# A change to a kernel

A Trainium2 kernel in raw Bass. Each change is traced through the code before it is run; then its result is given, and at the end why.

## The inputs

From the reference program:

~~~python
kernel_name = 'mk_cond_resid_d2_seqx_r2_a4591e'
_drawn_inputs = setup_inputs
def setup_inputs(seed: int=0):
    np.random.seed(seed)
    _w = jnp.asarray
    def _rec_inputs():
        import jax
        import jax.numpy as jnp
        _rk = jax.random.key(seed)
        x = -7.109e-05 + 0.9999 * jax.random.normal(jax.random.fold_in(_rk, 1), (8, 512, 2048), jnp.float32)
        _lenS = 512 - jax.random.randint(jax.random.fold_in(_rk, 7), (8,), 0, max(1, 512 // 4) + 1, jnp.int32)
        _lenS2 = 512 - jax.random.randint(jax.random.fold_in(_rk, 8), (8,), 0, max(1, 512 // 4) + 1, jnp.int32)
        itok_B_0_15 = jax.random.randint(jax.random.fold_in(_rk, 11), (8,), 0, 16, jnp.int32)
        itok_B_9_3973 = jax.random.randint(jax.random.fold_in(_rk, 12), (8,), 9, 1987, jnp.int32)
        return (x, itok_B_0_15, itok_B_9_3973)
    x, itok_B_0_15, itok_B_9_3973 = _rec_inputs()
    def _L0_cond_setup():
        import jax, jax.numpy as jnp
        import numpy as np
        MAX_LORAS = 16
        IN, OUT = (2048, 2048)
        B, S = (8, 1024)
        key = jax.random.key(seed)
        k1, k2, k3 = jax.random.split(key, 3)
        x = jax.random.normal(k1, (B, S, IN), dtype=jnp.float32)
        adapter_ids = jax.random.randint(k2, (B,), 0, MAX_LORAS)
        weight = jax.random.normal(k3, (MAX_LORAS, OUT, IN), dtype=jnp.float32) * 0.02
        return {'x': x, 'adapter_ids': adapter_ids, 'weight': weight}
    _L0_cond_all = _L0_cond_setup()
    _L0_cond_in = {k: v for k, v in _L0_cond_all.items() if k in ('weight',)}
    del _L0_cond_all
    def _L1_cond_setup():
        import jax, jax.numpy as jnp
        import numpy as np
        from jax import lax
        B, E, T = (32, 256, 2048)
        K = 5
        PAD = (K - 1) // 2
        key = jax.random.key(seed)
        k1, k2, k3 = jax.random.split(key, 3)
        x = jax.random.normal(k1, (B, E, T), dtype=jnp.float32)
        length = jax.random.randint(k2, (B,), 1, T + 1, dtype=jnp.int64)
        conv_w = jax.random.normal(k3, (1, 1, K), dtype=jnp.float32) * (1.0 / np.sqrt(K))
        return {'x': x, 'length': length, 'conv_w': conv_w}
    _L1_cond_all = _L1_cond_setup()
    _L1_cond_in = {k: v for k, v in _L1_cond_all.items() if k in ('conv_w',)}
    del _L1_cond_all
    return {'x': x, 'itok_B_0_15': itok_B_0_15, 'itok_B_9_3973': itok_B_9_3973, 'L0_cond_weight': _L0_cond_in['weight'], 'L1_cond_conv_w': _L1_cond_in['conv_w']}
def setup_inputs(seed=0):
    import zlib
    import numpy as np
    out = dict(_drawn_inputs(seed))
    spreads = {}
    factors = {'L1_cond_conv_w': 4.09}
    for name, (base, spread) in spreads.items():
        noise = np.random.default_rng([zlib.crc32(name.encode()), seed]).standard_normal(out[name].shape)
        drawn = base * np.exp(spread * noise) if base else spread * noise
        out[name] = jnp.asarray(drawn.astype(out[name].dtype))
    for name, factor in factors.items():
        out[name] = (out[name] * factor).astype(out[name].dtype)
    return out
~~~

## The kernel

This version passes the check below.

~~~python
from contextlib import ExitStack
import concourse.bass as bass
from concourse import mybir
ALU = mybir.AluOpType
ACT = mybir.ActivationFunctionType
AX_X = mybir.AxisListType.X
F32 = mybir.dt.float32
F32R = mybir.dt.float32r
BF16 = mybir.dt.bfloat16
I32 = mybir.dt.int32
P = 128
BLK = 32
QUADS = P // BLK
ROWS = 512
HALF = 256
ORDER = [("C", 0, 0), ("C", 0, 1), ("C", 0, 2), ("C", 0, 3), ("P", 2, 0), ("P", 2, 1),
         ("P", 1, 0), ("P", 1, 1), ("P", 5, 0), ("P", 5, 1), ("C", 1, 0), ("P", 6, 0), ("P", 6, 1),
         ("C", 1, 1), ("P", 3, 0), ("P", 3, 1), ("P", 7, 0), ("P", 7, 1), ("C", 1, 2), ("C", 1, 3),
         ("P", 4, 0), ("P", 4, 1)]
UNITS = len(ORDER)
UNIT = {u: i for i, u in enumerate(ORDER)}
RING = 3
ON_DVE = [("P", 1, 0), ("P", 1, 1), ("P", 5, 0), ("P", 5, 1)]
BETA, CL, GAMMA, EPS = range(4)
READS = ["cl21", "s1", "e1", "g11", "s2", "s3", "e12", "cl22", "b21"]
AREA = {2: (0, 1), 1: (2, 3), 5: (4, 5), 6: (7, 6), 3: (8, 9), 7: (10, 11), 4: (12, 13)}
A11, A12, A21, A22 = 4, 5, 6, 7
S1, S2, S3, S4 = 8, 6, 11, 9
X_HI = [("u", 0), ("u", 1), ("u", 2), ("u", 3), ("P", 2), ("P", 1), ("P", 4), ("P", 5), ("P", 6), ("P", 3), ("P", 7)]
X_LO_POOL = [("P", 2), ("P", 1), ("P", 4)]
X_LO_DVE = [("u", 0), ("u", 1), ("u", 2), ("u", 3), ("P", 5), ("P", 6), ("P", 3), ("P", 7)]
S_ORDER = [S1, S3, S2, S4]
S_NAMES = ["S1", "S3", "S2", "S4"]
def lora_gate_program(nc, x, adapter_ids, lengths, weight, conv_w, out):
    B, S, D = x.shape
    ADAPTERS, OUT_DIM, _ = weight.shape
    TAPS = conv_w.shape[-1]
    PAD = (TAPS - 1) // 2
    assert S == ROWS and OUT_DIM == D and D == 4 * ROWS
    CHUNKS = OUT_DIM // ROWS
    ST = S // P
    PAIRS = CHUNKS // 2
    N = B * PAIRS
    PAIR_COLS = 2 * ROWS
    ZS = 4
    RAWS = 6
    LOAD_INC = 16 * QUADS
    SETUP_STEPS = 12 + 2 * (CHUNKS - 1) + 1 + 2 * (TAPS - 1)
    x_v = x.rearrange("n (z c b) (q g i) -> n z g q b c i", z=ZS, b=BLK, q=QUADS, g=2)
    w_v = weight.rearrange("a (m z c b) (q g i) -> a m z g q b c i", m=CHUNKS, z=ZS, b=BLK, q=QUADS, g=2)
    res_v = x.rearrange("n (h t p) (r j) -> n r h p t j", h=2, p=P, r=PAIRS)
    out_v = out.rearrange("n (h t p) (r j) -> n r h p t j", h=2, p=P, r=PAIRS)
    pieces = []
    for z in range(ZS):
        pieces += [("x", 0, 1, z), ("w", 0, 0, 1, z)]
    pieces += [("x", 0, 0, z) for z in range(ZS)] + [("w", 0, 0, 0, z) for z in range(ZS)]
    for n in range(N):
        pieces += [("w", n, 1, 0, z) for z in range(ZS)]
        pieces += [("w", n, 1, 1, z) for z in range(ZS)]
        if n + 1 < N:
            if n % PAIRS == PAIRS - 1:
                pieces += [("x", n // PAIRS + 1, 1, z) for z in range(ZS)]
                pieces += [("x", n // PAIRS + 1, 0, z) for z in range(ZS)]
            pieces += [("w", n + 1, 0, 0, z) for z in range(ZS)]
            pieces += [("w", n + 1, 0, 1, z) for z in range(ZS)]
    HEAD = 14
    PIECE = {name: s for s, name in enumerate(pieces)}
    def turns(*name):
        return PIECE[name] + 1
    def unit(n, u):
        return UNITS * n + UNIT[u]
    def used(n, u):
        return unit(n, u) + 1
    def dve_los(n, u):
        return len(ON_DVE) * n + ON_DVE.index(u) + 1
    def pool_los(n, u):
        before = sum(v not in ON_DVE for v in ORDER[:UNIT[u] + 1])
        return (UNITS - len(ON_DVE)) * n + before
    def reads(n, name):
        return len(READS) * n + READS.index(name) + 1
    def x_his(b, what):
        return len(X_HI) * b + X_HI.index(what) + 1
    def x_los_pool(b, what):
        return len(X_LO_POOL) * b + X_LO_POOL.index(what) + 1
    def x_los_dve(b, what):
        return len(X_LO_DVE) * b + X_LO_DVE.index(what) + 1
    def sums_made(b, name):
        return len(S_NAMES) * b + S_NAMES.index(name) + 1
    T_ORDER = [(1, 0), (1, 1), (2, 0), (2, 1), (3, 0), (3, 1), (4, 0), (4, 1)]
    def ts_made(n, r, v):
        return len(T_ORDER) * n + T_ORDER.index((r, v)) + 1
    def row_sums(b):
        return 12 * (b + 1)
    with ExitStack() as ctx:
        def sb(name, shape, dt=F32):
            return ctx.enter_context(nc.sbuf_tensor(name, shape, dt))
        def sem(name):
            return ctx.enter_context(nc.semaphore(name))
        with nc.sbuf_tensor("xs32", [P, 14, 4, HALF], F32) as xs32:
            pass
        xs = sb("xs", [P, 14, 4, HALF], F32R)
        xc_hi = sb("xc_hi", [P, 8, ROWS], F32R)
        xc_lo = sb("xc_lo", [P, 8, ROWS], F32R)
        ring_hi = sb("ring_hi", [P, RING, 2 * ROWS], F32R)
        ring_lo = sb("ring_lo", [P, RING, 2 * ROWS], F32R)
        wblk = sb("wblk", [P, 4, 4, ROWS])
        wcl = sb("wcl", [P, 8, ROWS])
        raw = [sb(f"raw{i}", [P, ZS, HALF]) for i in range(RAWS)]
        x1 = sb("x1", [P, ST, D])
        column = sb("column", [P, ROWS])
        junk = sb("junk", [P, 4, HALF], BF16)
        band = sb("band", [P, 3, P])
        ids = sb("ids", [1, B], I32)
        len_i = sb("len_i", [P, B], I32)
        len_f = sb("len_f", [P, B])
        len_rel = sb("len_rel", [P, B])
        len_inv = sb("len_inv", [P, B])
        weigh = sb("weigh", [P, B, CHUNKS])
        start_f = sb("start_f", [P, B])
        start_i = sb("start_i", [P, B], I32)
        taps = sb("taps", [P, TAPS])
        part = sb("part", [P, ST, CHUNKS])
        weighed = sb("weighed", [P, ST, CHUNKS])
        mean = sb("mean", [P, ST + 2])
        gate = sb("gate", [P, ST])
        gate1 = sb("gate1", [P, ST])
        psum = ctx.enter_context(nc.psum_tensor("psum", [P, 4, 2, ROWS], F32))
        consts_loaded = sem("consts_loaded")
        ids_loaded = sem("ids_loaded")
        iota_ready = sem("iota_ready")
        setup_steps = sem("setup_steps")
        raw_loaded = [sem(f"raw_loaded{i}") for i in range(RAWS)]
        turned = sem("turned")
        t_made = sem("t_made")
        s_made = sem("s_made")
        hi_ready = sem("hi_ready")
        lo_pool = sem("lo_pool")
        lo_dve = sem("lo_dve")
        x_hi_ready = sem("x_hi_ready")
        x_lo_pool = sem("x_lo_pool")
        x_lo_dve = sem("x_lo_dve")
        unit_used = sem("unit_used")
        acc_read = sem("acc_read")
        residual_loaded = [[sem(f"residual_loaded{p}{h}") for h in range(2)] for p in range(PAIRS)]
        row_summed = sem("row_summed")
        masked_summed = sem("masked_summed")
        weighed_ready = sem("weighed_ready")
        mean_ready = sem("mean_ready")
        conv_ready = sem("conv_ready")
        gate_read = sem("gate_read")
        gate_ready = sem("gate_ready")
        scaled = sem("scaled")
        stored = [[sem(f"stored{p}{h}") for h in range(2)] for p in range(PAIRS)]
        block = ctx.enter_context(nc.Block())
        def area32(a):
            return xs32[:, a].rearrange("p j r -> p (j r)")
        def area(a):
            return xs[:, a].rearrange("p j r -> p (j r)")
        def x_staged(u):
            return area32(u)
        def chunk_cols(n, c):
            m = PAIRS * (n % PAIRS) + c
            return slice(m * ROWS, (m + 1) * ROWS)
        def wblk_half(slot, v):
            return wblk[:, slot, 2 * v:2 * v + 2, :].rearrange("p j o -> p (j o)")
        SLOT_OF = {2: 1, 1: 0, 5: 0, 6: 0, 3: 3, 7: 2, 4: 3}
        def unit_source(u):
            if u[0] == "C":
                return wcl[:, 2 * u[2]:2 * u[2] + 2, :].rearrange("p k o -> p (k o)")
            return wblk_half(SLOT_OF[u[1]], u[2])
        @block.sync
        def _(sp):
            sp.dma_start(ids[:, :], adapter_ids.rearrange("(a n) -> a n", a=1)).then_inc(ids_loaded, 16)
            def load(name, source):
                s = PIECE[name]
                if s >= RAWS:
                    sp.wait_ge(turned, s - RAWS + 1)
                for q in range(QUADS // 2 if s < HEAD else QUADS):
                    sp.dma_start(raw[s % RAWS][BLK * q:BLK * (q + 1)],
                                 source[:, q].rearrange("n b c i -> (n b) c i")).then_inc(raw_loaded[s % RAWS], 16)
            def load_x(b, g, z):
                load(("x", b, g, z), x_v[bass.ds(b, 1), z, g])
            def load_w(n, c, g, z, adapter):
                load(("w", n, c, g, z), w_v[bass.ds(adapter, 1), PAIRS * (n % PAIRS) + c, z, g])
            def load_residual(b, p):
                if b == 0 and p == 1:
                    sp.wait_ge(setup_steps, SETUP_STEPS)
                for h in (1, 0):
                    if b > 0:
                        sp.wait_ge(stored[p][h], b * 16)
                    sp.dma_start(x1[:, 2 * h:2 * h + 2, p * PAIR_COLS:(p + 1) * PAIR_COLS],
                                 res_v[bass.ds(b, 1), p, h].rearrange("n p t j -> (n p) t j")
                                 ).then_inc(residual_loaded[p][h], 16)
            def adapter_of(b):
                return sp.value_load(ids[0:1, b:b + 1], min_val=0, max_val=ADAPTERS - 1)
            load_x(0, 1, 0)
            sp.wait_ge(ids_loaded, 16)
            adapter = adapter_of(0)
            load_w(0, 0, 1, 0, adapter)
            for z in range(1, ZS):
                load_x(0, 1, z)
                load_w(0, 0, 1, z, adapter)
            for z in range(ZS):
                load_x(0, 0, z)
            for z in range(ZS):
                load_w(0, 0, 0, z, adapter)
            for n in range(N):
                b, p = n // PAIRS, n % PAIRS
                for g in range(2):
                    for z in range(ZS):
                        load_w(n, 1, g, z, adapter)
                if p == 0:
                    load_residual(b, 0)
                if p == PAIRS - 1 and n + 1 < N:
                    for g in (1, 0):
                        for z in range(ZS):
                            load_x(b + 1, g, z)
                    adapter = adapter_of(b + 1)
                if n + 1 < N:
                    for z in range(ZS):
                        load_w(n + 1, 0, 0, z, adapter)
                if p == 0:
                    load_residual(b, 1)
                if n + 1 < N:
                    for z in range(ZS):
                        load_w(n + 1, 0, 1, z, adapter)
            for p in range(PAIRS):
                for h in range(2):
                    sp.wait_ge(stored[p][h], B * 16)
        @block.vector
        def _(dve):
            step = [0]
            def chain(ins):
                step[0] += 1
                ins.then_inc(setup_steps, 1)
                dve.wait_ge(setup_steps, step[0])
            def prepare_lengths():
                dve.wait_ge(consts_loaded, 32)
                chain(nc.vector.memset(mean[:, :], 0.0))
                chain(nc.vector.memset(weigh[:, :, :], 0.0))
                chain(nc.vector.tensor_copy(len_f[:, :], len_i[:, :]))
                chain(nc.vector.reciprocal(len_inv[:, :], len_f[:, :]))
                chain(nc.vector.tensor_scalar(start_f[:, :], len_f[:, :], float(ROWS), float(ROWS),
                                              ALU.is_gt, ALU.mult))
                for m in range(2, CHUNKS):
                    chain(nc.vector.tensor_scalar(len_rel[:, :], len_f[:, :], float(m * ROWS), float(ROWS),
                                                  ALU.is_gt, ALU.mult))
                    chain(nc.vector.tensor_tensor(start_f[:, :], start_f[:, :], len_rel[:, :], ALU.add))
                chain(nc.vector.tensor_tensor(len_rel[:, :], len_f[:, :], start_f[:, :], ALU.subtract))
                chain(nc.vector.tensor_copy(start_i[:, :], start_f[:, :]))
                for m in range(CHUNKS - 1):
                    chain(nc.vector.tensor_scalar(weigh[:, :, m], len_f[:, :], float((m + 1) * ROWS), None,
                                                  ALU.is_gt))
                    chain(nc.vector.tensor_tensor(weigh[:, :, m], weigh[:, :, m], len_inv[:, :], ALU.mult))
                chain(nc.vector.tensor_copy(weigh[:, :, CHUNKS - 1], len_inv[:, :]))
            def prepare_band():
                term = junk[:, 0:3, :].bitcast(F32)
                distance = x1[:, 0, PAIR_COLS:PAIR_COLS + 3 * P].rearrange("p (n m) -> p n m", n=3)
                dve.wait_ge(iota_ready, 2)
                chain(nc.vector.tensor_scalar(band[:, :, :], distance, 0.0, taps[:, 0:1],
                                              ALU.is_equal, ALU.mult))
                for j in range(1, TAPS):
                    chain(nc.vector.tensor_scalar(term, distance, float(j), taps[:, j:j + 1],
                                                  ALU.is_equal, ALU.mult))
                    chain(nc.vector.tensor_tensor(band[:, :, :], band[:, :, :], term, ALU.add))
            def turn(name, to):
                s = PIECE[name]
                dve.wait_ge(raw_loaded[s % RAWS], LOAD_INC * (s // RAWS + 1))
                nc.vector.transpose(to.rearrange("p t (c b) -> p t c b", b=BLK),
                                    raw[s % RAWS][:, :, :].rearrange("p c (t i) -> p t c i", i=BLK)
                                    ).then_inc(turned, 1)
            def turn_blocks(n, c):
                if n > 0 or c == 1:
                    if c == 0:
                        dve.wait_ge(lo_pool, pool_los(n - 1, ("P", 6, 1)))
                    elif n > 0:
                        dve.wait_ge(lo_pool, pool_los(n - 1, ("P", 4, 1)))
                    if n > 0:
                        dve.wait_ge(t_made, ts_made(n - 1, 4, 1))
                for z in range(ZS):
                    turn(("w", n, c, 0, z),
                         wblk[:, 2 * c:2 * c + 2].rearrange("p s j o -> p (s j) o")[:, :, z * P:(z + 1) * P])
            def turn_plain(n, c):
                if c == 1:
                    dve.wait_ge(lo_pool, pool_los(n, ("C", 0, 3)))
                elif n > 0:
                    dve.wait_ge(lo_pool, pool_los(n - 1, ("C", 1, 3)))
                for z in range(ZS):
                    turn(("w", n, c, 1, z), wcl[:, :, z * P:(z + 1) * P])
            def turn_plain_x(b, z):
                if b > 0:
                    dve.wait_ge(unit_used, used(PAIRS * b - 1, ("P", 1, 1)))
                turn(("x", b, 1, z), xs32[:, 0:4].rearrange("p a j r -> p (a j r)").rearrange(
                    "p (k r) -> p k r", r=ROWS)[:, :, z * P:(z + 1) * P])
            def turn_block_x(b, z):
                if b > 0:
                    dve.wait_ge(unit_used, used(PAIRS * b - 1, ("P", 6, 1) if z >= ZS // 2 else ("P", 5, 1)))
                rows = slice(z % 2 * P, (z % 2 + 1) * P)
                at = A21 if z >= ZS // 2 else A11
                turn(("x", b, 0, z), xs32[:, at:at + 2].rearrange("p a j r -> p (a j) r")[:, :, rows])
            def lo_plain_x(b, u):
                dve.wait_ge(x_hi_ready, x_his(b, ("u", u)))
                ks = slice(2 * u, 2 * u + 2)
                nc.vector.tensor_tensor(xc_lo[:, ks, :].rearrange("p k r -> p (k r)"), x_staged(u),
                                        xc_hi[:, ks, :].rearrange("p k r -> p (k r)").bitcast(F32),
                                        ALU.subtract).then_inc(x_lo_dve, 1)
            def lo_x(b, r, source):
                hi, lo = AREA[r]
                dve.wait_ge(x_hi_ready, x_his(b, ("P", r)))
                nc.vector.tensor_tensor(area(lo), area32(source), area(hi).bitcast(F32),
                                        ALU.subtract).then_inc(x_lo_dve, 1)
            def sum_x(b, name, a, c, op):
                to = S_ORDER[S_NAMES.index(name)]
                nc.vector.tensor_tensor(area32(to), area32(a), area32(c), op).then_inc(s_made, 1)
            def make_s1(b):
                if b > 0:
                    dve.wait_ge(unit_used, used(PAIRS * b - 1, ("P", 3, 1)))
                dve.wait_ge(turned, turns("x", b, 0, ZS - 1))
                sum_x(b, "S1", A21, A22, ALU.add)
            def make_s234(b):
                if b > 0:
                    dve.wait_ge(unit_used, used(PAIRS * b - 1, ("P", 7, 1)))
                sum_x(b, "S3", A11, A21, ALU.subtract)
                dve.wait_ge(s_made, sums_made(b, "S3"))
                sum_x(b, "S2", S1, A11, ALU.subtract)
                dve.wait_ge(s_made, sums_made(b, "S2"))
                sum_x(b, "S4", A12, S2, ALU.subtract)
            def lo_w(n, u):
                g = unit(n, u)
                dve.wait_ge(hi_ready, g + 1)
                nc.vector.tensor_tensor(ring_lo[:, g % RING, :], unit_source(u),
                                        ring_hi[:, g % RING, :].bitcast(F32), ALU.subtract).then_inc(lo_dve, 1)
            def make_t(n, r, v):
                to, a, c = {1: (0, 2, 0), 2: (0, 3, 0), 3: (2, 3, 2), 4: (3, 1, 0)}[r]
                nc.vector.tensor_tensor(wblk_half(to, v), wblk_half(a, v), wblk_half(c, v),
                                        ALU.subtract).then_inc(t_made, 1)
            def make_t1(n, v):
                dve.wait_ge(turned, turns("w", n, 1, 0, ZS - 1))
                dve.wait_ge(lo_dve, dve_los(n, ("P", 1, v)))
                make_t(n, 1, v)
            def make_t2(n, v):
                dve.wait_ge(lo_dve, dve_los(n, ("P", 5, v)))
                make_t(n, 2, v)
            def make_t3(n, v):
                dve.wait_ge(t_made, ts_made(n, 1, v))
                make_t(n, 3, v)
            def make_t4(n, v):
                dve.wait_ge(lo_pool, pool_los(n, ("P", 3, v)))
                dve.wait_ge(t_made, ts_made(n, 3, v))
                make_t(n, 4, v)
            def add(n, name, acc, h, c, after=None):
                p = n % PAIRS
                dve.wait_ge(residual_loaded[p][h], (n // PAIRS + 1) * 16)
                if after is not None:
                    dve.wait_ge(acc_read, reads(n, after))
                part_of = x1[:, 2 * h:2 * h + 2, chunk_cols(n, c)]
                nc.vector.tensor_tensor(part_of, psum[:, acc], part_of, ALU.add).then_inc(acc_read, 1)
            def add_cl21(n):
                dve.wait_ge(unit_used, used(n, ("C", 0, 3)))
                add(n, "cl21", CL, 1, 0)
            def add_g11(n):
                dve.wait_ge(unit_used, used(n, ("P", 2, 1)))
                add(n, "g11", GAMMA, 0, 0, "s1")
            def add_s1(n):
                dve.wait_ge(unit_used, used(n, ("P", 1, 1)))
                add(n, "s1", BETA, 0, 0)
            def add_e1(n):
                dve.wait_ge(unit_used, used(n, ("P", 5, 1)))
                add(n, "e1", EPS, 1, 1)
            def add_s2(n):
                dve.wait_ge(unit_used, used(n, ("P", 6, 1)))
                add(n, "s2", BETA, 0, 1)
            def add_s3(n):
                dve.wait_ge(unit_used, used(n, ("P", 7, 1)))
                add(n, "s3", BETA, 1, 1, "e1")
            def add_e12(n):
                dve.wait_ge(unit_used, used(n, ("C", 1, 3)))
                add(n, "e12", EPS, 0, 1, "s2")
            def add_cl22(n):
                dve.wait_ge(unit_used, used(n, ("C", 1, 3)))
                add(n, "cl22", CL, 1, 1, "s3")
            def add_b21(n):
                dve.wait_ge(unit_used, used(n, ("P", 4, 1)))
                add(n, "b21", BETA, 1, 0, "cl21")
            def masked_sums(b, tiles, after):
                n = PAIRS * b + PAIRS - 1
                first = dve.value_load(start_i[0:1, b:b + 1], min_val=0, max_val=D - ROWS)
                dve.wait_ge(acc_read, reads(n, after))
                for t in tiles:
                    done = ST * b + t
                    if done > 0:
                        dve.wait_ge(masked_summed, done)
                    nc.vector.scalar_tensor_tensor(
                        out=junk[:, 0:2, :].rearrange("p a r -> p (a r)"),
                        in0=column[:, :], scalar=len_rel[:, b:b + 1],
                        in1=x1[:, t, bass.ds(first, ROWS)], op0=ALU.is_lt, op1=ALU.mult,
                        accum_out=part[:, t, CHUNKS - 1:CHUNKS]).then_inc(masked_summed, 1)
            def row_means(b):
                dve.wait_ge(row_summed, row_sums(b))
                dve.wait_ge(masked_summed, ST * (b + 1))
                nc.vector.tensor_tensor(weighed[:, :, :], part[:, :, :],
                                        weigh[:, b:b + 1, :].to_broadcast([P, ST, CHUNKS]),
                                        ALU.mult).then_inc(weighed_ready, 1)
                dve.wait_ge(weighed_ready, b + 1)
                nc.vector.tensor_reduce(mean[:, 1:ST + 1], weighed[:, :, :], AX_X, ALU.add).then_inc(mean_ready, 1)
            def finish_pair(n):
                add_b21(n)
                if n % PAIRS == PAIRS - 1:
                    b = n // PAIRS
                    masked_sums(b, range(2, ST), "b21")
                    row_means(b)
            for z in range(ZS):
                turn_plain_x(0, z)
                turn(("w", 0, 0, 1, z), wcl[:, :, z * P:(z + 1) * P])
            lo_plain_x(0, 0)
            for z in range(ZS):
                turn_block_x(0, z)
                if z < ZS - 1:
                    lo_plain_x(0, z + 1)
            make_s1(0)
            make_s234(0)
            turn_blocks(0, 0)
            for n in range(N):
                b, p = n // PAIRS, n % PAIRS
                ahead = p == PAIRS - 1 and n + 1 < N
                if n > 0:
                    finish_pair(n - 1)
                turn_blocks(n, 1)
                if p == 0:
                    if b > 0:
                        lo_plain_x(b, 3)
                        make_s234(b)
                turn_plain(n, 1)
                if p == 0:
                    dve.wait_ge(x_lo_pool, x_los_pool(b, ("P", 2)))
                    dve.wait_ge(s_made, sums_made(b, "S4"))
                    lo_x(b, 5, S1)
                add_cl21(n)
                lo_w(n, ("P", 1, 0))
                make_t1(n, 0)
                lo_w(n, ("P", 1, 1))
                make_t1(n, 1)
                lo_w(n, ("P", 5, 0))
                make_t2(n, 0)
                lo_w(n, ("P", 5, 1))
                add_s1(n)
                make_t2(n, 1)
                add_e1(n)
                if p == 0:
                    lo_x(b, 6, S2)
                make_t3(n, 0)
                make_t3(n, 1)
                add_g11(n)
                if p == 0:
                    lo_x(b, 3, S4)
                    lo_x(b, 7, S3)
                if n == 0:
                    prepare_lengths()
                    prepare_band()
                if ahead:
                    for z in range(ZS):
                        turn_plain_x(b + 1, z)
                    for z in range(ZS // 2):
                        turn_block_x(b + 1, z)
                add_s2(n)
                if ahead:
                    for z in range(ZS // 2, ZS):
                        turn_block_x(b + 1, z)
                make_t4(n, 0)
                make_t4(n, 1)
                if ahead:
                    lo_plain_x(b + 1, 0)
                    lo_plain_x(b + 1, 1)
                    make_s1(b + 1)
                if n + 1 < N:
                    turn_blocks(n + 1, 0)
                add_s3(n)
                if n + 1 < N:
                    turn_plain(n + 1, 0)
                add_e12(n)
                add_cl22(n)
                if p == PAIRS - 1:
                    masked_sums(b, range(2), "e12")
                if ahead:
                    lo_plain_x(b + 1, 2)
            finish_pair(N - 1)
            assert step[0] == SETUP_STEPS
        @block.scalar
        def _(act):
            def load_head(name, source):
                s = PIECE[name]
                if s >= RAWS:
                    act.wait_ge(turned, s - RAWS + 1)
                for q in range(QUADS // 2, QUADS):
                    act.dma_start(raw[s % RAWS][BLK * q:BLK * (q + 1)],
                                  source[:, q].rearrange("n b c i -> (n b) c i")).then_inc(raw_loaded[s % RAWS], 16)
            def round_w(n, u):
                g = unit(n, u)
                if g >= RING:
                    act.wait_ge(unit_used, g - RING + 1)
                if u[0] == "C":
                    act.wait_ge(turned, turns("w", n, u[1], 1, ZS - 1))
                elif u[1] in (1, 2):
                    act.wait_ge(turned, turns("w", n, 0, 0, ZS - 1))
                elif u[1] == 3:
                    act.wait_ge(turned, turns("w", n, 1, 0, ZS - 1))
                else:
                    act.wait_ge(t_made, ts_made(n, {5: 1, 6: 2, 7: 3, 4: 4}[u[1]], u[2]))
                nc.scalar.copy(ring_hi[:, g % RING, :], unit_source(u)).then_inc(hi_ready, 1)
            def round_plain_x(b, u):
                if b > 0:
                    act.wait_ge(unit_used, used(PAIRS * b - 1, ("C", 1, u)))
                act.wait_ge(turned, turns("x", b, 1, ZS - 1))
                nc.scalar.copy(xc_hi[:, 2 * u:2 * u + 2, :].rearrange("p k r -> p (k r)"), x_staged(u)
                               ).then_inc(x_hi_ready, 1)
            def round_x(r, source):
                nc.scalar.copy(area(AREA[r][0]), area32(source)).then_inc(x_hi_ready, 1)
            def round_x2(b):
                act.wait_ge(x_lo_dve, x_los_dve(b, ("u", 0)))
                act.wait_ge(turned, turns("x", b, 0, ZS - 1))
                round_x(2, A12)
            def round_x1(b):
                act.wait_ge(x_lo_dve, x_los_dve(b, ("u", 2)))
                round_x(1, A11)
            def round_x4(b):
                if b > 0:
                    act.wait_ge(unit_used, used(PAIRS * b - 1, ("P", 4, 1)))
                round_x(4, A22)
            def round_x5(b):
                act.wait_ge(s_made, sums_made(b, "S2"))
                act.wait_ge(x_lo_pool, x_los_pool(b, ("P", 1)))
                round_x(5, S1)
            def round_x6(b):
                act.wait_ge(x_lo_pool, x_los_pool(b, ("P", 4)))
                act.wait_ge(s_made, sums_made(b, "S2"))
                round_x(6, S2)
            def round_x3(b):
                act.wait_ge(s_made, sums_made(b, "S4"))
                act.wait_ge(x_lo_dve, x_los_dve(b, ("P", 5)))
                round_x(3, S4)
            def round_x7(b):
                act.wait_ge(s_made, sums_made(b, "S3"))
                round_x(7, S3)
            summed = [0]
            def row_sum(n, c, h, after):
                m = PAIRS * (n % PAIRS) + c
                if m == CHUNKS - 1:
                    return
                act.wait_ge(acc_read, reads(n, after))
                for t in range(2 * h, 2 * h + 2):
                    if summed[0] > 0:
                        act.wait_ge(row_summed, summed[0])
                    nc.scalar.activation(junk[:, 2:4, :].rearrange("p a r -> p (a r)"),
                                         x1[:, t, chunk_cols(n, c)], ACT.Copy,
                                         accum_out=part[:, t, m:m + 1]).then_inc(row_summed, 1)
                    summed[0] += 1
            def open_gate(b):
                act.wait_ge(conv_ready, b + 1)
                nc.scalar.activation(gate[:, :], psum[:, EPS, 0, 0:ST], ACT.Sigmoid).then_inc(gate_read, 1)
                act.wait_ge(gate_read, b + 1)
                nc.scalar.add(gate1[:, :], gate[:, :], 1.0).then_inc(gate_ready, 1)
                act.wait_ge(gate_ready, b + 1)
            scalings = [0]
            def scale(p, t):
                cols = slice(p * PAIR_COLS, (p + 1) * PAIR_COLS)
                nc.scalar.mul(x1[:, t, cols], x1[:, t, cols], gate1[:, t:t + 1]).then_inc(scaled, 1)
                scalings[0] += 1
            def store(b, p, h):
                act.wait_ge(scaled, scalings[0])
                act.dma_start(out_v[bass.ds(b, 1), p, h].rearrange("n p t j -> (n p) t j"),
                              x1[:, 2 * h:2 * h + 2, p * PAIR_COLS:(p + 1) * PAIR_COLS]).then_inc(stored[p][h], 16)
            load_head(("x", 0, 1, 0), x_v[bass.ds(0, 1), 0, 1])
            act.wait_ge(ids_loaded, 16)
            adapter = act.value_load(ids[0:1, 0:1], min_val=0, max_val=ADAPTERS - 1)
            load_head(("w", 0, 0, 1, 0), w_v[bass.ds(adapter, 1), 0, 0, 1])
            for z in range(1, ZS):
                load_head(("x", 0, 1, z), x_v[bass.ds(0, 1), z, 1])
                load_head(("w", 0, 0, 1, z), w_v[bass.ds(adapter, 1), 0, z, 1])
            for z in range(ZS):
                load_head(("x", 0, 0, z), x_v[bass.ds(0, 1), z, 0])
            for z in range(HEAD - 3 * ZS):
                load_head(("w", 0, 0, 0, z), w_v[bass.ds(adapter, 1), 0, z, 0])
            act.dma_start(len_i[:, :], lengths.rearrange("(a n) -> a n", a=1).to_broadcast([P, B])
                          ).then_inc(consts_loaded, 16)
            act.dma_start(taps[:, :], conv_w.rearrange("a b k -> (a b) k").to_broadcast([P, TAPS])
                          ).then_inc(consts_loaded, 16)
            for u in range(4):
                round_plain_x(0, u)
                if u < RING:
                    round_w(0, ("C", 0, u))
            for n in range(N):
                b, p = n // PAIRS, n % PAIRS
                ahead = p == PAIRS - 1 and n + 1 < N
                closing = p == 0 and b > 0
                if n > 0:
                    round_w(n, ("C", 0, 0))
                    if closing:
                        round_plain_x(b, 3)
                    round_w(n, ("C", 0, 1))
                    round_w(n, ("C", 0, 2))
                    row_sum(n - 1, 1, 0, "e12")
                    row_sum(n - 1, 1, 1, "cl22")
                    row_sum(n - 1, 0, 1, "b21")
                if p == 0:
                    round_x2(b)
                round_w(n, ("C", 0, 3))
                if p == 0:
                    round_x1(b)
                if closing:
                    open_gate(b - 1)
                    scale(0, 2)
                    scale(0, 3)
                    store(b - 1, 0, 1)
                round_w(n, ("P", 2, 0))
                if closing:
                    scale(0, 0)
                if p == 0:
                    round_x4(b)
                round_w(n, ("P", 2, 1))
                if closing:
                    scale(0, 1)
                    store(b - 1, 0, 0)
                if p == 0:
                    round_x5(b)
                round_w(n, ("P", 1, 0))
                round_w(n, ("P", 1, 1))
                round_w(n, ("P", 5, 0))
                round_w(n, ("P", 5, 1))
                if closing:
                    scale(1, 2)
                round_w(n, ("C", 1, 0))
                if closing:
                    scale(1, 3)
                    store(b - 1, 1, 1)
                round_w(n, ("P", 6, 0))
                if p == 0:
                    round_x6(b)
                round_w(n, ("P", 6, 1))
                round_w(n, ("C", 1, 1))
                row_sum(n, 0, 0, "g11")
                if p == 0:
                    round_x3(b)
                    round_x7(b)
                if closing:
                    scale(1, 0)
                    scale(1, 1)
                    store(b - 1, 1, 0)
                round_w(n, ("P", 3, 0))
                round_w(n, ("P", 3, 1))
                if ahead:
                    round_plain_x(b + 1, 0)
                round_w(n, ("P", 7, 0))
                round_w(n, ("P", 7, 1))
                if ahead:
                    round_plain_x(b + 1, 1)
                round_w(n, ("C", 1, 2))
                round_w(n, ("C", 1, 3))
                round_w(n, ("P", 4, 0))
                round_w(n, ("P", 4, 1))
                if ahead:
                    round_plain_x(b + 1, 2)
            row_sum(N - 1, 0, 1, "b21")
            open_gate(B - 1)
            for p in range(PAIRS):
                for h in (1, 0):
                    for t in range(2 * h, 2 * h + 2):
                        scale(p, t)
                    store(B - 1, p, h)
        @block.gpsimd
        def _(pool):
            distance = x1[:, 0, PAIR_COLS:PAIR_COLS + 3 * P].rearrange("p (n m) -> p n m", n=3)
            for n, shift in enumerate((0, -P, P)):
                last = nc.gpsimd.iota(distance[:, n, :], pattern=[[-1, P]], base=shift + PAD,
                                      channel_multiplier=1, allow_small_or_imprecise_dtypes=True)
            last.then_inc(iota_ready, 1)
            nc.gpsimd.iota(column[:, :], pattern=[[1, ROWS]], base=0, channel_multiplier=0,
                           allow_small_or_imprecise_dtypes=True).then_inc(iota_ready, 1)
            def lo_w(n, u):
                g = unit(n, u)
                pool.wait_ge(hi_ready, g + 1)
                nc.gpsimd.tensor_tensor(ring_lo[:, g % RING, :], unit_source(u),
                                        ring_hi[:, g % RING, :].bitcast(F32), ALU.subtract).then_inc(lo_pool, 1)
            def lo_x(b, r, source):
                hi, lo = AREA[r]
                pool.wait_ge(x_hi_ready, x_his(b, ("P", r)))
                nc.gpsimd.tensor_tensor(area(lo), area32(source), area(hi).bitcast(F32),
                                        ALU.subtract).then_inc(x_lo_pool, 1)
            for n in range(N):
                b, p = n // PAIRS, n % PAIRS
                for u in range(4):
                    lo_w(n, ("C", 0, u))
                if p == 0:
                    pool.wait_ge(x_lo_dve, x_los_dve(b, ("u", 1)))
                    lo_x(b, 2, A12)
                lo_w(n, ("P", 2, 0))
                if p == 0:
                    pool.wait_ge(x_lo_dve, x_los_dve(b, ("u", 3)))
                    lo_x(b, 1, A11)
                lo_w(n, ("P", 2, 1))
                if p == 0:
                    lo_x(b, 4, A22)
                lo_w(n, ("C", 1, 0))
                lo_w(n, ("P", 6, 0))
                lo_w(n, ("P", 6, 1))
                lo_w(n, ("C", 1, 1))
                lo_w(n, ("P", 3, 0))
                lo_w(n, ("P", 3, 1))
                lo_w(n, ("P", 7, 0))
                lo_w(n, ("P", 7, 1))
                lo_w(n, ("C", 1, 2))
                lo_w(n, ("C", 1, 3))
                lo_w(n, ("P", 4, 0))
                lo_w(n, ("P", 4, 1))
        @block.tensor
        def _(pe):
            def wait_lo(n, u):
                if u in ON_DVE:
                    pe.wait_ge(lo_dve, dve_los(n, u))
                else:
                    pe.wait_ge(lo_pool, pool_los(n, u))
            def plain(n, u, tiles, first, last):
                _, c, w = u
                g = unit(n, u)
                for t in tiles:
                    acc = psum[:, (EPS if c else GAMMA) if t < 2 else CL, t % 2, :]
                    rows = slice(t * P, (t + 1) * P)
                    for k in range(2):
                        hi = ring_hi[:, g % RING, k * ROWS:(k + 1) * ROWS]
                        nc.tensor.matmul(acc, xc_hi[:, 2 * w + k, rows], hi, start=first(t) and k == 0, stop=False,
                                         skip_group_check=True)
                        nc.tensor.matmul(acc, xc_lo[:, 2 * w + k, rows], hi, start=False, stop=False,
                                         skip_group_check=True)
                wait_lo(n, u)
                for t in tiles:
                    acc = psum[:, (EPS if c else GAMMA) if t < 2 else CL, t % 2, :]
                    rows = slice(t * P, (t + 1) * P)
                    for k in range(2):
                        mm = nc.tensor.matmul(acc, xc_hi[:, 2 * w + k, rows], ring_lo[:, g % RING, k * ROWS:(k + 1) * ROWS],
                                              start=False, stop=last and k == 1, skip_group_check=True)
                return mm
            def chunk_unit(n, c, w):
                u = ("C", c, w)
                pe.wait_ge(hi_ready, unit(n, u) + 1)
                if n % PAIRS == 0 and c == 0:
                    pe.wait_ge(x_lo_dve, x_los_dve(n // PAIRS, ("u", w)))
                return u
            def product(n, r, acc, first):
                b = n // PAIRS
                hi, lo = AREA[r]
                for v in range(2):
                    u = ("P", r, v)
                    g = unit(n, u)
                    pe.wait_ge(hi_ready, g + 1)
                    if n % PAIRS == 0 and v == 0:
                        if ("P", r) in X_LO_POOL:
                            pe.wait_ge(x_lo_pool, x_los_pool(b, ("P", r)))
                        else:
                            pe.wait_ge(x_lo_dve, x_los_dve(b, ("P", r)))
                    for h in range(2):
                        rows = slice(h * P, (h + 1) * P)
                        for j in range(2):
                            w_hi = ring_hi[:, g % RING, j * ROWS:(j + 1) * ROWS]
                            nc.tensor.matmul(psum[:, acc, h, :], xs[:, hi, 2 * v + j, rows], w_hi,
                                             start=first and v == 0 and j == 0, stop=False, skip_group_check=True)
                            nc.tensor.matmul(psum[:, acc, h, :], xs[:, lo, 2 * v + j, rows], w_hi,
                                             start=False, stop=False, skip_group_check=True)
                    wait_lo(n, u)
                    for h in range(2):
                        rows = slice(h * P, (h + 1) * P)
                        for j in range(2):
                            mm = nc.tensor.matmul(psum[:, acc, h, :], xs[:, hi, 2 * v + j, rows],
                                                  ring_lo[:, g % RING, j * ROWS:(j + 1) * ROWS],
                                                  start=False, stop=v == 1 and j == 1, skip_group_check=True)
                    mm.then_inc(unit_used, 1)
            def convolve(b):
                acc = psum[:, EPS, 0, 0:ST]
                pe.wait_ge(mean_ready, b + 1)
                pe.wait_ge(acc_read, reads(PAIRS * b + PAIRS - 1, "e12"))
                nc.tensor.matmul(acc, band[:, 0, :], mean[:, 1:ST + 1], start=True, stop=False)
                nc.tensor.matmul(acc, band[:, 1, :], mean[:, 0:ST], start=False, stop=False)
                nc.tensor.matmul(acc, band[:, 2, :], mean[:, 2:ST + 2], start=False, stop=True).then_inc(conv_ready, 1)
            for n in range(N):
                b, p = n // PAIRS, n % PAIRS
                for w in range(4):
                    u = chunk_unit(n, 0, w)
                    if w == 0 and n > 0:
                        pe.wait_ge(acc_read, reads(n - 1, "cl22"))
                    plain(n, u, range(ST), lambda t: w == 0, w == 3).then_inc(unit_used, 1)
                    if w == 1 and p == 0 and b > 0:
                        convolve(b - 1)
                product(n, 2, GAMMA, False)
                if n > 0:
                    pe.wait_ge(acc_read, reads(n - 1, "b21"))
                product(n, 1, BETA, True)
                if p == 0 and b > 0:
                    pe.wait_ge(gate_read, b)
                product(n, 5, EPS, True)
                u = chunk_unit(n, 1, 0)
                pe.wait_ge(acc_read, reads(n, "cl21"))
                plain(n, u, (2, 3), lambda t: True, False)
                pe.wait_ge(acc_read, reads(n, "e1"))
                plain(n, u, (0, 1), lambda t: False, False).then_inc(unit_used, 1)
                pe.wait_ge(acc_read, reads(n, "s1"))
                product(n, 6, BETA, False)
                u = chunk_unit(n, 1, 1)
                plain(n, u, (2, 3, 0, 1), lambda t: False, False).then_inc(unit_used, 1)
                product(n, 3, EPS, False)
                pe.wait_ge(acc_read, reads(n, "s2"))
                product(n, 7, BETA, False)
                for w in (2, 3):
                    u = chunk_unit(n, 1, w)
                    plain(n, u, (2, 3, 0, 1), lambda t: False, w == 3).then_inc(unit_used, 1)
                pe.wait_ge(acc_read, reads(n, "s3"))
                product(n, 4, BETA, False)
            convolve(B - 1)
def kernel(x, itok_B_0_15, itok_B_9_3973, L0_cond_weight, L1_cond_conv_w):
    import numpy as np
    import concourse.bacc as bacc
    from concourse.bass_utils import run_bass_kernel_spmd
    arrays = {
        "x": np.ascontiguousarray(x),
        "adapter_ids": np.ascontiguousarray(itok_B_0_15),
        "lengths": np.ascontiguousarray(itok_B_9_3973),
        "weight": np.ascontiguousarray(L0_cond_weight),
        "conv_w": np.ascontiguousarray(L1_cond_conv_w),
    }
    nc = bacc.Bacc("TRN2", target_bir_lowering=False, num_devices=1, dynamic_dma_scratch_size=1024)
    aps = {name: nc.dram_tensor(name, a.shape, mybir.dt.from_np(a.dtype), kind="ExternalInput").ap()
           for name, a in arrays.items()}
    out = nc.dram_tensor("out", arrays["x"].shape, F32, kind="ExternalOutput").ap()
    lora_gate_program(nc, aps["x"], aps["adapter_ids"], aps["lengths"], aps["weight"], aps["conv_w"], out)
    r = run_bass_kernel_spmd(nc, [arrays], core_ids=[0])
    return r.results[0]["out"]
~~~

## The check

Each version is built for the chip and then run in the instruction-level simulator with its race detector on. The run must end, and the outputs must be finite and agree with the reference within bounds. A version can fail by a data race, a semaphore race, a deadlock, NaN or inf, wrong values, a read of memory that it has not written, or a refusal by the build. The simulator fills memory that was never written with NaN and refuses most reads of bytes that still belong to an earlier tile.

## Change 1, to the kernel above

~~~diff
--- before.py
+++ after.py
@@ -219,11 +219,13 @@
                 if n + 1 < N:
                     for z in range(ZS):
                         load_w(n + 1, 0, 0, z, adapter)
-                if p == 0:
+                if p == 0 and b > 0:
                     load_residual(b, 1)
                 if n + 1 < N:
                     for z in range(ZS):
                         load_w(n + 1, 0, 1, z, adapter)
+                if n == 0:
+                    load_residual(b, 1)
             for p in range(PAIRS):
                 for h in range(2):
                     sp.wait_ge(stored[p][h], B * 16)
@@ -309,6 +311,10 @@
                 dve.wait_ge(x_hi_ready, x_his(b, ("P", r)))
                 nc.vector.tensor_tensor(area(lo), area32(source), area(hi).bitcast(F32),
                                         ALU.subtract).then_inc(x_lo_dve, 1)
+            def lo_x5(b):
+                dve.wait_ge(x_lo_pool, x_los_pool(b, ("P", 2)))
+                dve.wait_ge(s_made, sums_made(b, "S4"))
+                lo_x(b, 5, S1)
             def sum_x(b, name, a, c, op):
                 to = S_ORDER[S_NAMES.index(name)]
                 nc.vector.tensor_tensor(area32(to), area32(a), area32(c), op).then_inc(s_made, 1)
@@ -412,30 +418,30 @@
             for z in range(ZS):
                 turn_plain_x(0, z)
                 turn(("w", 0, 0, 1, z), wcl[:, :, z * P:(z + 1) * P])
+            turn_block_x(0, 0)
+            turn_block_x(0, 1)
             lo_plain_x(0, 0)
-            for z in range(ZS):
-                turn_block_x(0, z)
-                if z < ZS - 1:
-                    lo_plain_x(0, z + 1)
+            turn_block_x(0, 2)
+            turn_block_x(0, 3)
+            lo_plain_x(0, 1)
+            turn_blocks(0, 0)
+            lo_plain_x(0, 2)
+            lo_plain_x(0, 3)
             make_s1(0)
-            make_s234(0)
-            turn_blocks(0, 0)
             for n in range(N):
                 b, p = n // PAIRS, n % PAIRS
                 ahead = p == PAIRS - 1 and n + 1 < N
+                closing = p == 0 and b > 0
                 if n > 0:
                     finish_pair(n - 1)
                 turn_blocks(n, 1)
                 if p == 0:
                     if b > 0:
                         lo_plain_x(b, 3)
-                        make_s234(b)
+                    make_s234(b)
                 turn_plain(n, 1)
-                if p == 0:
-                    dve.wait_ge(x_lo_pool, x_los_pool(b, ("P", 2)))
-                    dve.wait_ge(s_made, sums_made(b, "S4"))
-                    lo_x(b, 5, S1)
-                add_cl21(n)
+                if closing:
+                    lo_x5(b)
                 lo_w(n, ("P", 1, 0))
                 make_t1(n, 0)
                 lo_w(n, ("P", 1, 1))
@@ -443,6 +449,9 @@
                 lo_w(n, ("P", 5, 0))
                 make_t2(n, 0)
                 lo_w(n, ("P", 5, 1))
+                if n == 0:
+                    lo_x5(b)
+                add_cl21(n)
                 add_s1(n)
                 make_t2(n, 1)
                 add_e1(n)
@@ -454,15 +463,14 @@
                 if p == 0:
                     lo_x(b, 3, S4)
                     lo_x(b, 7, S3)
-                if n == 0:
-                    prepare_lengths()
-                    prepare_band()
                 if ahead:
                     for z in range(ZS):
                         turn_plain_x(b + 1, z)
                     for z in range(ZS // 2):
                         turn_block_x(b + 1, z)
                 add_s2(n)
+                if n == 0:
+                    prepare_lengths()
                 if ahead:
                     for z in range(ZS // 2, ZS):
                         turn_block_x(b + 1, z)
@@ -479,6 +487,8 @@
                     turn_plain(n + 1, 0)
                 add_e12(n)
                 add_cl22(n)
+                if n == 0:
+                    prepare_band()
                 if p == PAIRS - 1:
                     masked_sums(b, range(2), "e12")
                 if ahead:
@@ -620,11 +630,13 @@
                 if closing:
                     scale(0, 1)
                     store(b - 1, 0, 0)
-                if p == 0:
+                if closing:
                     round_x5(b)
                 round_w(n, ("P", 1, 0))
                 round_w(n, ("P", 1, 1))
                 round_w(n, ("P", 5, 0))
+                if n == 0:
+                    round_x5(b)
                 round_w(n, ("P", 5, 1))
                 if closing:
                     scale(1, 2)
~~~

### Trace

1. Hunks in order.
   - SP: `load_residual(b, 1)` for b = 0 moves behind the `load_w(1, 0, 1, z)` loads. Touches `x1` pair-1 columns, `setup_steps`, `residual_loaded[1][h]`.
   - DVE: new helper `lo_x5` (same two waits, same `lo_x(b, 5, S1)`).
   - DVE head: the order of `turn_block_x`, `lo_plain_x`, `turn_blocks(0, 0)`, `make_s1(0)` changes. Touches `xs32`, `xc_lo`, `wblk`, `raw`, `turned`, `x_lo_dve`, `s_made`.
   - DVE loop: `make_s234(0)` moves behind `turn_blocks(0, 1)`; `lo_x5(0)` and every `add_cl21` move behind `lo_w(n, ("P", 5, 1))`. Touches areas 4, 5, 6, 8, 9 and 11, `x1`, `s_made`, `x_lo_dve`, `acc_read`, PSUM CL.
   - DVE: `prepare_lengths` moves behind `add_s2(0)`; `prepare_band` moves behind `add_cl22(0)`. Touches `weigh`, `mean`, `start_i`, `band`, `junk`, `x1`, `setup_steps`.
   - ACT: `round_x5(0)` moves behind `round_w(0, ("P", 5, 0))`. Touches area 4, `x_hi_ready`.

2. SP: can the moved residual deadlock? Its wait is `sp.wait_ge(setup_steps, SETUP_STEPS)`, met after `prepare_band`. Before that DVE runs `turn_blocks(1, 0)` and `turn_plain(1, 0)`, which need w(1,0,0,z) and w(1,0,1,z). SP issues both sets before the residual now; in the old place w(1,0,1,z) would have stood behind it. What SP then holds back is w(1,1,...), first turned at n = 1. The adds of n = 0 wait on `residual_loaded[0][h]` only. No cycle. The scratch `distance` lies in `x1[:, 0, PAIR_COLS:...]`, and the DMA overwrites it only after all setup steps.

3. Head order against the counts. The pieces are x(0,1)/w(0,0,1) interleaved (0..7), x(0,0,z) (8..11), w(0,0,0,z) (12..15). DVE turns 8, 9, 10, 11, then 12..15, then (0,1): the same order, so `turned` counts hold. ACT's last `load_head` is s = 13 and waits `turned` >= 8, met by the first eight turns; it precedes `round_plain_x(0, 0)`, which `lo_plain_x(0, 0)` waits for. `x_lo_dve` still goes u0, u1, u2, u3. `turn_blocks(0, 0)` between u1 and u2 waits for raw loads alone. No stall for ever here.

4. Area reuse at n = 0. `make_s1` reads areas 6 and 7 and writes 8; `make_s234` writes 11, 6, 9 with `s_made` waits between.
   - `round_x2` writes area 0 after u0's residue; pool's area 1 follows u1; `round_x1`'s area 2 follows u2; pool's area 3 follows u3. These waits name counts, so the new spacing does not loosen them.
   - `round_x5` writes area 4 after S2 (the last reader of A11 on DVE) and after pool's P1. `lo_x5` writes area 5 after pool's P2 and S4. Both pairs of waits travel with the calls.

5. Do the x counts stay in list order? `X_HI` wants ..., P4, P5, P6: ACT issues `round_x4`, then `round_x5` behind P5,0, then `round_x6`. `X_LO_DVE` wants u3, P5, P6: `lo_x5(0)` precedes `lo_x(0, 6, S2)`. Both agree.

6. Ring cycle at n = 0? P5,0 is unit 8 and needs `unit_used` >= 6 (through P2,1). P5,1 is unit 9 and needs 7, which is P1,0, whose x residue comes from pool and whose w residue is DVE's first `lo_w`. `round_x5` needs S2, issued by DVE before `lo_w`, and pool's P1. DVE's `lo_w(P5,1)` needs `hi_ready` 10, and `lo_x5` follows it; PE's P5 then starts. Nothing in that chain needs P5's x residue early. It runs.

7. `add_cl21` later: `READS` begins cl21, s1, e1, and the new order is cl21, s1, e1. PE needs cl21 only before C1,0, which follows P5, and DVE reaches the add without C1,0. PE meanwhile writes GAMMA, BETA and EPS, other banks than CL.

8. `prepare_lengths`: its outputs `weigh`, `mean`, `start_i`, `len_rel` are first used by `masked_sums(0, ...)` and `row_means(0)` at n = 1 and later. Each step is chained. `consts_loaded` 32 comes from ACT's early DMAs. Harmless.

9. `prepare_band`: which bytes does it use besides `band`? `term = junk[:, 0:3, :].bitcast(F32)`, three of four 256-element rows of `junk`. ACT's `row_sum` writes `junk[:, 2:4, :]`. They share row `junk[:, 2, :]`, 512 bytes on every partition. What orders them?
   - Old place: after `lo_x(0, 7, S3)`. That waits `x_hi_ready` for P7, which ACT issues after `row_sum(0, 0, 0, "g11")`; the Trainium skill's PSUM page makes ScalarE's queue strict FIFO. The next `row_sum`, `row_sum(0, 1, 0, "e12")`, waited on `add_e12(0)`, which DVE issued after the chained band steps. So both neighbours were closed.
   - New place: after `add_e12(0)` and `add_cl22(0)`. The earlier neighbour is still closed. The later one is not: `act.wait_ge(acc_read, reads(0, "e12"))` waits for 7, and `row_sum(0, 1, 1, "cl22")` waits for 8. Both values are reached before DVE starts `prepare_band`.

10. Does some other wait hold ACT back? Before `row_sum(0, 1, 0, "e12")` at n = 1, ACT runs `round_w(1, C,0,0..2)`, units 22, 23, 24, needing `unit_used` 20, 21, 22. The last is P4,1 of n = 0. PE's P4 needs `acc_read` s3, the pool residues, and t4 through ACT's hi: all before `prepare_band` in DVE order. `turned` for w(1,0,1,3) is likewise earlier. In `row_sum`, m = 2·0 + 1 = 1, not 3, so it does not return early. No ACT wait names `setup_steps`, and none depends on a DVE step after `add_cl22(0)`. In the other direction, `prepare_band` waits on `iota_ready` and its own `setup_steps`, and `add_cl22` waits for units and s3, never for `row_summed`.

11. So DVE writes and reads `term` over `junk[:, 2]` while ACT's `row_sum(0, 1, 0)` and `row_sum(0, 1, 1)` write the same row, with no ordering edge either way. `row_sum(0, 0, 1, "b21")` waits on `add_b21(0)`, which follows the band, so it is ordered. If the writes do interleave, the third block of `band` (shift +P) would also get wrong terms; the missing order exists on every schedule.

12. Remaining ACT change: `open_gate`, `scale` and `store` at closing pairs keep their place; for b > 0 `round_x5` and `lo_x5` stand where they did. No new operand shape appears, so the build has nothing fresh to refuse.

13. Weighing: deadlock, count order and area reuse all close. The one fault is the unordered overlap of `term` and ACT's scratch in `junk`, caused by moving `prepare_band` past `add_e12` and `add_cl22`. Wrong values would be only a possible consequence; the race is there regardless of timing. The forecast is that the race detector reports a data race on `junk` between VectorE and ScalarE.

Verdict before the run: it fails with a data race (chance of passing: 4 in 100).

### Result

The version failed with a data race.

~~~text
RaceCondition: Single-core race (core 0)
WRITE(junk) without proper synchronization with prior op WRITE(junk) which is DVE instruction #88, but this WRITE is only synchronized with DVE instructions through #81.
Prior Instruction I-6004 : DVE TensorScalarPtr wait:S[setup_steps]>=23 out=[dt.float32@junk_set:[[512, 128], [1, 384]]] in=[dt.float32@x1_set+1024:[[8192, 128], [1, 384]], 3, dt.float32@taps_set+3:[[5, 128], [1, 1]]] op0=AluOpType.is_equal reverse0=False op1=AluOpType.mult reverse1=False apply_transpose=False is_tensor_scalar_addr=False is_scalar_tensor_tensor=False is_tensor_tensor_scan=False negate_second_output=False  update:S[setup_steps]++1
Current Instruction I-8466 : ACT Activation wait:S[row_summed]>=2 out=[dt.bfloat16@junk_set+512:[[1024, 128], [1, 512]], dt.float32@part_set+1:[[16, 128], [1, 1]]] in=[dt.float32@x1_set+512:[[8192, 128], [1, 512]], 0, 1, 0] func=ActivationFunctionType.Copy  update:S[row_summed]++1
~~~

## Trying a fix

Steps 9 to 11 found it. DVE #88 is the fourth tap's `term` write after `setup_steps` 23; I-8466 is `row_sum(0, 1, 0, "e12")`, its `row_summed` 2 counting pair 0's two sums. By recount #81 is `add_e12(0)`. Band must precede that add.

~~~diff
--- before.py
+++ after.py
@@ -486,8 +486,8 @@
                 if n + 1 < N:
                     turn_plain(n + 1, 0)
+                if n == 0:
+                    prepare_band()
                 add_e12(n)
                 add_cl22(n)
-                if n == 0:
-                    prepare_band()
                 if p == PAIRS - 1:
                     masked_sums(b, range(2), "e12")
~~~

The `acc_read` 7 that releases the ACT sum now follows all nine chained band steps. The earlier `row_sum` stays closed by the P7 wait. `turn_plain(1, 0)` still precedes the band, and SP loads its pieces before the residual, so no cycle arises; the step total stays 27. The remaining risk is a second fault of the change that this race hid, though the head's counts and area reuse close on recount. Chance of passing: 93 in 100.

The patched version passed the check.

The run confirms that the band ahead of `add_e12(0)` closes the race, and no second fault shows in the simulator; the patched version was not run on a chip. The patch cures the fault but gives up part of the change: `add_e12(0)` and `add_cl22(0)` now queue behind the band. "Band must precede that add" is too strong: a scratch for `term` that ACT does not write would also do.

## Why change 1 failed

The deciding rule is that engines run independently and order only through semaphores, so unsynced access to the same memory is a real hazard (the Trainium skill's architecture page). Before the change, P7's `x_hi_ready` wait and the later `add_e12` enclosed the band.

On a chip, ACT's scratch could replace `term` values before they are added into `band`, and every later convolution would use that band (not run).

The trace in hindsight. The forecast was right. Step 9 decided it, and step 10 closed the other routes by which ACT could have been held back. The stopped run settled none of the later closings; the patched version keeps the moved residual load, `lo_x5` and `add_cl21` and shows no race or deadlock there in the simulator. It tested these hunks together, so none is proven alone.

To carry over. When a routine that borrows scratch moves past an instruction whose increment another engine awaits, list every other user of those bytes and find again the wait that orders each one before and after the new place.
